# A change to a kernel

A Trainium2 kernel in Tile for eight cores. Each change is traced through the code before it is run; then its result is given, and at the end why.

## The inputs

From the reference program:

~~~python
kernel_name = 'mk_adaln_d1_jaxref_r4_7e2388'
~~~

The reference program's inputs, by name, type and shape, before any split over the cores:

~~~text
L0_attn_query: bfloat16 [4, 2048, 256]
L0_attn_Wq: bfloat16 [256, 256]
L0_attn_Wk: bfloat16 [256, 256]
L0_attn_Wv: bfloat16 [256, 256]
L0_attn_Wo: bfloat16 [256, 256]
L0_attn_lambda_q1: bfloat16 [8]
L0_attn_lambda_k1: bfloat16 [8]
L0_attn_lambda_q2: bfloat16 [8]
L0_attn_lambda_k2: bfloat16 [8]
L0_attn_subln_w: bfloat16 [16]
L0_ffn_weight: bfloat16 [256, 256]
L0_c: bfloat16 [4, 256]
L0_wmod: bfloat16 [256, 1536]
~~~

## The kernel

This version passes the check below.

~~~python
import contextlib
from collections import deque
import numpy as np
import concourse.bass as bass
from concourse import mybir
from concourse.libnrt import PhysicalAddress, get_dma_mask_from_physical, logical_to_physical_core_id
from concourse.masks import make_identity
F32 = mybir.dt.float32
BF16 = mybir.dt.bfloat16
I16 = mybir.dt.int16
I32 = mybir.dt.int32
AF = mybir.ActivationFunctionType
ALU = mybir.AluOpType
AX = mybir.AxisListType
LAMBDA_INIT = float(0.8 - 0.6 * np.exp(-0.3 * 12))
EPS = 1e-5
QSCALE = float(8 ** -0.5 * 128.0 * np.log2(np.e))
EXP_SCALE = float(np.log(2.0) / 128.0)
C0 = 2.015625
THETA = float(np.log2(0.33180817732757184))
T_BIAS = float(127 * 128 + 128.0 * THETA)
SUM_LO, SUM_HI = float(2.0 ** -60), float(2.0 ** 100)
def input_shard_spec():
    return {
        "L0_attn_query": (("core_a", "core_b"), None, None),
        "L0_c": (("core_a", "core_b"), None),
    }
def kernel(tc, ins, outs):
    nc = tc.nc
    out = outs[0]
    xq = ins["L0_attn_query"]
    pid = nc.partition_id()
    half = pid % 2
    with (
        tc.tile_pool(name="const", bufs=1) as cp,
        tc.tile_pool(name="work", bufs=2) as wp,
        tc.tile_pool(name="epool", bufs=8) as ep,
        tc.tile_pool(name="dpool", bufs=4) as dp,
        contextlib.ExitStack() as stack,
    ):
        PSUM = bass.MemoryType.PSUM
        nc.scalar.preload_act_table_set("natural_log_exp_and_others")
        x_t = [cp.tile([128, 8, 256], BF16, name=f"x{hx}") for hx in range(2)]
        wmod = cp.tile([128, 2, 1536], BF16, name="wmod")
        wmod_v = ins["L0_wmod"][:, :].rearrange("(o p) f -> p o f", p=128)
        cT = cp.tile([128, 2], BF16, name="cT")
        lamv = cp.tile([128, 4, 8], BF16, name="lamv")
        subrow = cp.tile([128, 16], BF16, name="subrow")
        def load_x(hx, j):
            src_off = half * 1024 if hx == 0 else (1 - half) * 1024
            xv = xq[0, bass.ds(src_off, 1024), :].rearrange("(p t) e -> p t e", p=128)
            nc.sync.dma_start(out=x_t[hx][:, 4 * j:4 * j + 4, :], in_=xv[:, 4 * j:4 * j + 4, :])
        def load_w(name, eng):
            t = cp.tile([128, 2, 256], BF16, name="n_" + name)
            eng.dma_start(out=t[:], in_=ins[name][:, :].rearrange("(o p) e -> p o e", p=128))
            return t
        nc.scalar.dma_start(out=cT[:], in_=ins["L0_c"][0, :].rearrange("(o p) -> p o", p=128),
                            allow_slow_non_contiguous=True)
        load_x(0, 0)
        wk_n = load_w("L0_attn_Wk", nc.sync)
        nc.sync.dma_start(out=wmod[:, :, 0:512], in_=wmod_v[:, :, 0:512])
        wq_n = load_w("L0_attn_Wq", nc.sync)
        wv_n = load_w("L0_attn_Wv", nc.sync)
        load_x(0, 1)
        load_x(1, 0)
        load_x(1, 1)
        for j, nm in enumerate(("q1", "k1", "q2", "k2")):
            nc.sync.dma_start(out=lamv[:, j, :],
                              in_=ins["L0_attn_lambda_" + nm][:].partition_broadcast(128))
        nc.sync.dma_start(out=subrow[:], in_=ins["L0_attn_subln_w"][:].partition_broadcast(128))
        nc.sync.dma_start(out=wmod[:, :, 512:1536], in_=wmod_v[:, :, 512:1536])
        wo_n = load_w("L0_attn_Wo", nc.sync)
        wf_n = load_w("L0_ffn_weight", nc.sync)
        ident = cp.tile([128, 128], BF16, name="ident")
        epsb = cp.tile([128, 1], F32, name="epsb")
        nc.gpsimd.memset(epsb[:], EPS)
        make_identity(nc, ident[:])
        mask4 = cp.tile([128, 4], F32, name="mask4")
        v_t = [cp.tile([128, 4, 16, 32], BF16, name=f"v{sc}") for sc in range(4)]
        v0_t = [cp.tile([128, 4, 16, 32], BF16, name=f"w{sc}") for sc in range(4)]
        ones = cp.tile([128, 128], F32, name="ones")
        onesb = cp.tile([128, 128], BF16, name="onesb")
        def v_pads(sc):
            for vt, one in ((v_t[sc], 1.0), (v0_t[sc], C0)):
                nc.gpsimd.memset(vt[:].bitcast(F32)[:, :, :, 8:16], 0.0)
                nc.gpsimd.memset(vt[:, :, :, 16:17], one)
        mod = cp.tile([128, 12], F32, name="mod")
        opc = cp.tile([128, 4], F32, name="opc")
        silu = cp.tile([128, 2], BF16, name="silu")
        kT = [cp.tile([128, 2, 512], BF16, name=f"kT{sc}") for sc in range(4)]
        qm = [cp.tile([128, 2, 4, 512], BF16, name=f"qm{t}") for t in range(2)]
        xTs = [cp.tile([128, 2, 512], BF16, name=f"xT{sc}") for sc in range(4)]
        qts = {}
        lnb = {}
        ps = {}
        def bank(name, tag="d", dt=F32):
            return ps["a"].tile([128, 512 if dt == F32 else 1024], dt, name=name, tag=tag)
        def rstd_of(dst, src, scale):
            nc.scalar.activation(dst, src, AF.Ln, bias=epsb[:, 0:1], scale=scale)
            nc.scalar.activation(dst, dst, AF.Exp, scale=-0.5)
        def mod_part(j0, j1, pmod):
            for j in range(j0, j1):
                for o in range(2):
                    nc.tensor.matmul(pmod[:, j:j + 1], lhsT=wmod[:, o, 128 * j:128 * j + 128],
                                     rhs=silu[:, o:o + 1], start=(o == 0), stop=(o == 1))
            nc.vector.tensor_copy(mod[:, j0:j1], pmod[:, j0:j1])
        def transpose_w(src, pt):
            for o in range(2):
                for e in range(2):
                    nc.tensor.transpose(pt[:, 256 * e + 128 * o:256 * e + 128 * o + 128],
                                        src[:, o, 128 * e:128 * e + 128], ident[:])
        def bn(sc, ts):
            if sc not in lnb:
                lnb[sc] = wp.tile([128, 4, 2], F32, name="mv")
            sts = [wp.tile([128, 6], F32, name="st", bufs=4) for t in ts]
            for t, st in zip(ts, sts):
                nc.vector.bn_stats(out=st[:], in_=x_t[sc // 2][:, (sc % 2) * 4 + t, :])
            for t, st in zip(ts, sts):
                nc.vector.bn_aggr(out=lnb[sc][:, t, :], in_=st[:])
        def ln_rstd(sc):
            mv = lnb[sc]
            rs = wp.tile([128, 4], F32, name="rs")
            rstd_of(rs[:], mv[:, :, 1], 1.0)
            lnb[sc] = (mv, rs)
        def ln_nmr(sc):
            mv, rs = lnb.pop(sc)
            nmr = wp.tile([128, 4], F32, name="nmr")
            nc.vector.scalar_tensor_tensor(out=nmr[:], in0=mv[:, :, 0], scalar=-1.0, in1=rs[:],
                                           op0=ALU.mult, op1=ALU.mult)
            return rs, nmr
        def ln_norm(sc, engs):
            rs, nmr = ln_nmr(sc)
            xh = wp.tile([128, 4, 256], BF16, name="xh")
            for t in range(4):
                engs[t].tensor_scalar(out=xh[:, t, :], in0=x_t[sc // 2][:, (sc % 2) * 4 + t, :],
                                      scalar1=rs[:, t:t + 1], scalar2=nmr[:, t:t + 1],
                                      op0=ALU.mult, op1=ALU.add)
            lnb[sc] = xh
        def x_tr(sc, px0, px1):
            xh = lnb.pop(sc)
            for e, px in ((0, px0), (1, px1)):
                for t in range(4):
                    nc.tensor.transpose(px[:, 128 * t:128 * t + 128], xh[:, t, 128 * e:128 * e + 128], ident[:])
        def x_affine(dst, px, e, k, on_act):
            if on_act:
                nc.scalar.activation(dst, px, AF.Identity, bias=mod[:, 3 * k + e:3 * k + e + 1],
                                     scale=opc[:, k + e:k + e + 1])
            else:
                nc.vector.tensor_scalar(out=dst, in0=px, scalar1=opc[:, k + e:k + e + 1],
                                        scalar2=mod[:, 3 * k + e:3 * k + e + 1], op0=ALU.mult, op1=ALU.add)
        def proj(dst, w, sc, f):
            for e in range(2):
                nc.tensor.matmul(dst, lhsT=w[:, 256 * e + 128 * f:256 * e + 128 * f + 128], rhs=xTs[sc][:, e, :],
                                 start=(e == 0), stop=(e == 1))
        def v_mm(pv, sc, tp):
            for t in range(2):
                for e in range(2):
                    nc.tensor.matmul(pv[:, 256 * t:256 * t + 256],
                                     lhsT=xTs[sc][:, e, 128 * (2 * tp + t):128 * (2 * tp + t) + 128],
                                     rhs=wvT[:, 256 * e:256 * e + 256], start=(e == 0), stop=(e == 1))
            return v_t[sc][:, 2 * tp:2 * tp + 2, :, 0:16], pv[:].rearrange("p (t h d) -> p t h d", t=2, d=16)
        def v0_of(sc):
            nc.gpsimd.tensor_scalar(out=v0_t[sc][:, :, :, 0:16], in0=v_t[sc][:, :, :, 0:16],
                                    scalar1=C0, scalar2=0.0, op0=ALU.mult, op1=ALU.add)
        def mask_q(eng, tch, c, i):
            eng.tensor_scalar(out=qm[tch][:, c, i, :], in0=qts[(tch, c)][:], scalar1=mask4[:, i:i + 1],
                              scalar2=0.0, op0=ALU.mult, op1=ALU.add)
        cf = cp.tile([128, 2], F32, name="cf")
        sg = cp.tile([128, 2], F32, name="sg")
        wkT = cp.tile([128, 512], BF16, name="wkT")
        wqT = cp.tile([128, 512], BF16, name="wqT")
        wvT = cp.tile([128, 512], BF16, name="wvT")
        pool_ops, vec_ops = nc.gpsimd, nc.vector
        ET = mybir.EngineType
        def manual():
            m = tc.manual_schedule(engines={ET.PE, ET.Activation, ET.DVE, ET.Pool})
            m.__enter__()
            return m
        order = [manual()]
        with tc.tile_pool(name="ps_p", bufs=1, space=PSUM) as pp:
            def pbank(name, dt=BF16):
                return pp.tile([128, 1024 if dt == BF16 else 512], dt, name=name)
            ptk, ptq, ptv = pbank("ptk"), pbank("ptq"), pbank("ptv")
            pmod = pbank("pmod0", F32)
            px0, px1 = pbank("px0"), pbank("px1")
            pk, pq = pbank("pk0", F32), pbank("pq0", F32)
            junk = cp.tile([128, 256], F32, name="junk")
            nc.vector.memset(junk[:], 0.0)
            def warm(n):
                for _ in range(n):
                    nc.tensor.matmul(pq[:], lhsT=junk[:, 0:64].bitcast(BF16), rhs=junk[:].bitcast(BF16),
                                     start=True, stop=True)
            warm(9)
            nc.vector.tensor_copy(cf[:], cT[:])
            nc.scalar.activation(sg[:], cf[:], AF.Exp, scale=-1.0)
            nc.vector.tensor_scalar(out=sg[:], in0=sg[:], scalar1=1.0, scalar2=3.0e38, op0=ALU.add, op1=ALU.min)
            nc.vector.reciprocal(out=sg[:], in_=sg[:])
            nc.vector.tensor_mul(silu[:], sg[:], cf[:])
            nc.vector.tensor_reduce(
                out=mask4[:], in_=ident[:].rearrange("p (r i d) -> p i r d", r=4, i=4),
                op=ALU.add, axis=AX.XY)
            nc.vector.tensor_scalar_mul(mask4[:], mask4[:], QSCALE)
            transpose_w(wk_n, ptk)
            nc.scalar.copy(wkT[:], ptk[:, 0:512])
            mod_part(0, 4, pmod)
            warm(6)
            bn(0, range(4))
            transpose_w(wq_n, ptq)
            ln_rstd(0)
            warm(4)
            ln_norm(0, (vec_ops, vec_ops, pool_ops, vec_ops))
            nc.vector.tensor_scalar_add(opc[:, 0:2], mod[:, 2:4], 1.0)
            nc.scalar.copy(wqT[:], ptq[:, 0:512])
            x_tr(0, px0, px1)
            x_affine(xTs[0][:, 0, :], px0[:, 0:512], 0, 0, False)
            x_affine(xTs[0][:, 1, :], px1[:, 0:512], 1, 0, True)
            proj(pk[:], wkT, 0, 0)
            proj(pq[:], wqT, 0, 0)
            nc.scalar.copy(kT[0][:, 0, :], pk[:])
            nc.vector.tensor_scalar_mul(qm[0][:, 0, 0, :], pq[:], mask4[:, 0:1])
            transpose_w(wv_n, ptv)
            nc.scalar.copy(wvT[:], ptv[:, 0:512])
            qts[(0, 0)] = wp.tile([128, 512], BF16, name="qt", bufs=4)
            nc.vector.tensor_copy(qts[(0, 0)][:], pq[:])
            v_pads(0)
            bn(1, range(4))
            every = cp.tile([128, 8, 1024], BF16, name="every")
        ps["a"] = stack.enter_context(tc.tile_pool(name="ps_a", bufs=1, space=PSUM, reuse_waits="tile"))
        ps_s = tc.tile_pool(name="ps_s", bufs=2, space=PSUM, reuse_waits="tile")
        ps["s"] = ps_s.__enter__()
        def prep_items(sc):
            def tr():
                px = bank("px", "d", BF16)
                x_tr(sc, px[:, 0:512], px[:, 512:1024])
                for e in range(2):
                    x_affine(xTs[sc][:, e, :], px[:, 512 * e:512 * e + 512], e, 0, False)
            def k0():
                pk = bank("pk")
                proj(pk[:], wkT, sc, 0)
                nc.vector.tensor_copy(kT[sc][:, 0, :], pk[:])
            return [tr, k0] + v_items(sc)
        def v_items(sc):
            def vv(tp):
                pv = bank("pv")
                nc.vector.tensor_copy(*v_mm(pv, sc, tp))
                if tp == 1:
                    v0_of(sc)
            return [lambda: vv(0), lambda: vv(1)]
        def k1(sc):
            pk = bank("pk")
            proj(pk[:], wkT, sc, 1)
            nc.vector.tensor_copy(kT[sc][:, 1, :], pk[:])
        def q_item(tch, c):
            pq = bank("pq")
            proj(pq[:], wqT, tch, c)
            qts[(tch, c)] = wp.tile([128, 512], BF16, name="qt", bufs=4)
            nc.vector.tensor_copy(qts[(tch, c)][:], pq[:])
        gate = cp.tile([128, 4], F32, name="gate")
        g_abs = cp.tile([128, 4], F32, name="g_abs")
        nlam = cp.tile([128, 1], F32, name="nlam")
        woT = cp.tile([128, 2, 256], BF16, name="woT")
        wfT = cp.tile([128, 2, 256], BF16, name="wfT")
        wo_s = cp.tile([128, 2, 256], BF16, name="wo_s")
        subs = cp.tile([128, 1], F32, name="subs")
        wabs = cp.tile([128, 2, 256], F32, name="wabs")
        wsum = cp.tile([128, 1], F32, name="wsum")
        wsc = cp.tile([128, 1], F32, name="wsc")
        hsc = cp.tile([128, 2], F32, name="hsc")
        gsc = cp.tile([128, 2], F32, name="gsc")
        tpos = cp.tile([128, 2, 256], BF16, name="tpos")
        tneg = cp.tile([128, 2, 256], BF16, name="tneg")
        def w_lam():
            lp = cp.tile([128, 2, 8], F32, name="lp")
            ls = cp.tile([128, 2], F32, name="ls")
            nc.vector.tensor_mul(lp[:, 0, :], lamv[:, 0, :], lamv[:, 1, :])
            nc.vector.tensor_mul(lp[:, 1, :], lamv[:, 2, :], lamv[:, 3, :])
            nc.vector.tensor_reduce(out=ls[:], in_=lp[:], op=ALU.add, axis=AX.X)
            nc.scalar.activation(ls[:], ls[:], AF.Exp)
            nc.vector.tensor_sub(nlam[:], ls[:, 1:2], ls[:, 0:1])
            nc.vector.tensor_scalar_add(nlam[:], nlam[:], -LAMBDA_INIT)
        def w_mod():
            mod_part(4, 12, bank("pmod"))
            nc.vector.tensor_scalar_add(opc[:, 2:4], mod[:, 8:10], 1.0)
        def w_gate():
            for k, j in ((0, 4), (2, 10)):
                g, ab = gate[:, k:k + 2], g_abs[:, k:k + 2]
                nc.vector.scalar_tensor_tensor(out=ab, in0=mod[:, j:j + 2], scalar=-1.0, in1=mod[:, j:j + 2],
                                               op0=ALU.mult, op1=ALU.max)
                nc.vector.tensor_scalar(out=g, in0=mod[:, j:j + 2], scalar1=0.0, scalar2=2.0,
                                        op0=ALU.is_ge, op1=ALU.mult)
            nc.vector.tensor_scalar_max(g_abs[:], g_abs[:], 0.25)
            nc.vector.scalar_tensor_tensor(out=gate[:], in0=gate[:], scalar=-1.0, in1=g_abs[:],
                                           op0=ALU.add, op1=ALU.mult)
        def w_sub():
            sel = cp.tile([128, 16], F32, name="sel")
            nc.vector.tensor_reduce(out=sel[:], in_=ident[:].rearrange("p (j d) -> p d j", d=16),
                                    op=ALU.add, axis=AX.X)
            nc.vector.tensor_mul(sel[:], sel[:], subrow[:])
            nc.vector.tensor_reduce(out=subs[:], in_=sel[:], op=ALU.add, axis=AX.X)
            nc.vector.tensor_scalar_mul(subs[:], subs[:], 1.0 - LAMBDA_INIT)
        def w_o1():
            for o in range(2):
                nc.vector.tensor_scalar_mul(wo_s[:, o, :], wo_n[:, o, :], gate[:, o:o + 1])
        def w_o2():
            pt = bank("pt", "d", BF16)
            transpose_w(wo_s, pt)
            nc.vector.tensor_scalar_mul(woT[:].rearrange("p e f -> p (e f)"), pt[:, 0:512], subs[:, 0:1])
        def w_f1():
            nc.vector.scalar_tensor_tensor(out=wabs[:], in0=wf_n[:], scalar=-1.0, in1=wf_n[:],
                                           op0=ALU.mult, op1=ALU.max)
        def w_f2():
            nc.vector.tensor_reduce(out=wsum[:], in_=wabs[:], op=ALU.add, axis=AX.XY)
        def w_f3():
            pws = bank("pws")
            nc.tensor.matmul(pws[:, 0:1], lhsT=ones[:], rhs=wsum[:], start=True, stop=True)
            nc.vector.tensor_scalar(out=wsc[:], in0=pws[:, 0:1], scalar1=1.0 / 65536.0, scalar2=EPS,
                                    op0=ALU.mult, op1=ALU.max)
            nc.vector.tensor_scalar_mul(hsc[:, 0:1], wsc[:], 0.5)
            nc.vector.tensor_scalar_mul(hsc[:, 1:2], wsc[:], -0.5)
            nc.vector.tensor_scalar_mul(gsc[:], gate[:, 2:4], wsc[:, 0:1])
        def w_f4():
            nc.vector.tensor_scalar(out=tpos[:], in0=wf_n[:], scalar1=hsc[:, 0:1], scalar2=None, op0=ALU.is_gt)
            nc.vector.tensor_scalar(out=tneg[:], in0=wf_n[:], scalar1=hsc[:, 1:2], scalar2=None, op0=ALU.is_lt)
        def w_f5():
            nc.vector.tensor_sub(tpos[:], tpos[:], tneg[:])
        def w_f6():
            for o in range(2):
                nc.vector.tensor_scalar_mul(tpos[:, o, :], tpos[:, o, :], gsc[:, o:o + 1])
        def w_f7():
            pt = bank("pt", "d", BF16)
            transpose_w(tpos, pt)
            nc.vector.tensor_copy(wfT[:].rearrange("p e f -> p (e f)"), pt[:, 0:512])
        def masks2(tch, c, i):
            mask_q(vec_ops, tch, c, i)
            mask_q(vec_ops, tch, c, i + 1)
        yt = [cp.tile([128, 4, 256], BF16, name=f"y{t}") for t in range(2)]
        x2 = cp.tile([128, 4, 256], F32, name="x2")
        an = cp.tile([128, 2, 16, 2, 16], BF16, name="an")
        aT = cp.tile([128, 2, 512], BF16, name="aT")
        recs = [cp.tile([128, 8, 16], F32, name=f"recs{t}") for t in range(2)]
        urgent, bg = deque(), deque()
        pair = {}
        def finish_group(tch, c, i, hf, av):
            nb = 16 if hf is None else 8
            bs = slice(0, 16) if hf is None else slice(8 * hf, 8 * hf + 8)
            ut = wp.tile([128, 16, 32], F32, name="ut", bufs=3)
            nc.vector.transpose(out=ut[:, 0:nb, :].rearrange("p b d -> p (b d)"), in_=av[:, 0:32 * nb])
            rec = recs[tch][:, 4 * c + i, bs]
            st = {}
            def even():
                nc.vector.reciprocal(out=rec, in_=ut[:, 0:nb, 16])
                pair[0] = wp.tile([128, 16, 16], F32, name="un0")
                nc.vector.tensor_mul(pair[0][:, 0:nb, :], ut[:, 0:nb, 0:16],
                                     rec.unsqueeze(2).to_broadcast([128, nb, 16]))
            def odd():
                nc.vector.reciprocal(out=rec, in_=ut[:, 0:nb, 16])
                un = wp.tile([128, 16, 16], F32, name="un1")
                nc.vector.scalar_tensor_tensor(out=un[:, 0:nb, :], in0=ut[:, 0:nb, 0:16], scalar=nlam[:, 0:1],
                                               in1=rec.unsqueeze(2).to_broadcast([128, nb, 16]),
                                               op0=ALU.mult, op1=ALU.mult)
                st["un"] = un
            def odd2():
                at = wp.tile([128, 16, 16], F32, name="at")
                nc.vector.tensor_add(at[:, 0:nb, :], pair[0][:, bs, :], st["un"][:, 0:nb, :])
                st["at"] = at[:, 0:nb, :]
            def odd3():
                sq = wp.tile([128, 16, 16], F32, name="sq", bufs=1)
                nc.vector.tensor_mul(sq[:, 0:nb, :], st["at"], st["at"])
                ms = wp.tile([128, 16], F32, name="ms")
                nc.vector.tensor_reduce(out=ms[:, 0:nb], in_=sq[:, 0:nb, :], op=ALU.add, axis=AX.X)
                st["ms"] = ms[:, 0:nb]
            def odd4():
                rstd_of(st["ms"], st["ms"], 1.0 / 16.0)
            def odd5():
                nc.vector.tensor_mul(an[:, c, bs, i // 2, :], st["at"],
                                     st["ms"].unsqueeze(2).to_broadcast([128, nb, 16]))
            def odd6():
                nc.vector.transpose(out=aT[:, c, 32 * bs.start:32 * bs.stop],
                                    in_=an[:, c, bs].rearrange("p b i d -> p (b i d)"))
            urgent.extend([even] if i % 2 == 0 else [odd, odd2, odd3, odd4, odd5] + ([odd6] if i == 3 else []))
        flags = [cp.tile([128, 1], I32, name=f"flag{t}") for t in range(2)]
        okc = cp.tile([128, 128], BF16, name="okc")
        oks = [cp.tile([128, 4], BF16, name=f"oks{t}") for t in range(2)]
        okrow = cp.tile([1, 256], BF16, name="okrow")
        oktot = cp.tile([1, 1], F32, name="oktot")
        ROWS_OK = 2 * 128.0 * 128.0 - 0.5
        def check_rows(tch, k, a, b):
            rv = recs[tch][:].rearrange("p g b -> p (g b)")[:, a:b]
            for bound, op in ((1.0 / SUM_HI, ALU.is_ge), (1.0 / SUM_LO, ALU.is_le)):
                nc.vector.tensor_scalar(out=okc[:, a:b], in0=rv, scalar1=bound, scalar2=None, op0=op, op1=ALU.add,
                                        accum_out=oks[tch][:, k:k + 1])
                k += 1
        def check_early():
            check_rows(0, 0, 0, 128)
            nc.sync.dma_start(out=okrow[0:1, :], in_=oks[0][:, 0:2])
        def check_early2():
            nc.vector.tensor_reduce(out=oktot[:], in_=okrow[:], op=ALU.add, axis=AX.X)
            nc.vector.tensor_scalar(out=flags[0][0:1, :], in0=oktot[:], scalar1=ROWS_OK, scalar2=None, op0=ALU.is_lt)
        def check_late(p):
            for k in range(4):
                nc.tensor.matmul(p[:, 0:1], lhsT=onesb[:], rhs=oks[1][:, k:k + 1], start=(k == 0), stop=(k == 3))
            nc.vector.tensor_scalar(out=flags[1][:], in0=p[:, 0:1], scalar1=ROWS_OK, scalar2=None, op0=ALU.is_lt)
        def guarded(tch, sp, dd):
            coef = cp.tile([128, 2], F32, name=f"coef{tch}")
            m4 = cp.tile([128, 4], F32, name=f"m4_{tch}")
            nmx = cp.tile([128, 1], F32, name=f"nmx{tch}")
            rc = cp.tile([128, 2, 16], F32, name=f"rc{tch}")
            zero = cp.tile([128, 32], BF16, name=f"zero{tch}")
            dg = [t[:].bitcast(F32).rearrange("p e f -> p (e f)") for t in xTs]
            flat = wmod[:].rearrange("p o f -> p (o f)")
            kc, qg = flat[:, 0:2048], flat[:, 2048:2560]
            qs, ks, vs = (flat[:, 2560 + 128 * k:2688 + 128 * k] for k in range(3))
            vg = x_t[1][:].rearrange("p t e -> p (t e)").rearrange("p (s r d) -> p s r d", s=16, r=4)
            ebs = [t[:].rearrange("p e f -> p (e f)") for t in (wo_s, tpos, tneg)]
            ut = wabs[:].rearrange("p e f -> p (e f)").rearrange("p (b d) -> p b d", d=32)
            un, at, sq = (t[:].bitcast(F32).rearrange("p o e -> p (o e)").rearrange("p (b d) -> p b d", d=16)
                          for t in (wk_n, wq_n, wv_n))
            nc.vector.memset(coef[:, 0:1], 1.0)
            nc.vector.tensor_copy(coef[:, 1:2], nlam[:])
            nc.vector.memset(zero[:], 0.0)
            with tc.For_i(0, 2) as c, tc.For_i(0, 2) as ii:
                for sc in range(4):
                    nc.vector.tensor_copy(kc[:, 512 * sc:512 * sc + 512],
                                          kT[sc][:].rearrange("p c s -> p (c s)")[:, bass.ds(c * 512, 512)])
                    for r in range(4):
                        nc.vector.tensor_copy(
                            vg[:, 4 * sc:4 * sc + 4, r, :],
                            v_t[sc][:].rearrange("p s h d -> p s (h d)")[:, :, bass.ds(c * 256 + ii * 32 + 64 * r, 32)])
                nc.vector.memset(at, 0.0)
                with tc.For_i(0, 2) as j:
                    nc.vector.tensor_copy(qg, qm[tch][:].rearrange("p c i t -> p (c i t)")[
                        :, bass.ds(c * 2048 + ii * 1024 + j * 512, 512)])
                    with tc.For_i(0, 4) as tt:
                        nc.vector.tensor_copy(qs, qg[:, bass.ds(tt * 128, 128)])
                        for r in range(4):
                            rows = slice(32 * r, 32 * r + 32)
                            for sc in range(4):
                                nc.tensor.matmul(sp[sc % 3], lhsT=qs[rows, :], rhs=kc[rows, 512 * sc:512 * sc + 512],
                                                 start=True, stop=True)
                                nc.vector.tensor_reduce(out=m4[:, sc:sc + 1], in_=sp[sc % 3], op=ALU.max, axis=AX.X)
                            nc.vector.tensor_reduce(out=nmx[:], in_=m4[:], op=ALU.max, axis=AX.X, negate=True)
                            nc.vector.tensor_scalar_mul(dg[r][:, bass.ds(tt * 128, 128)], ident[:], nmx[:, 0:1])
                    for r in range(4):
                        nc.tensor.matmul(dd[32 * r:32 * r + 32, :], lhsT=zero[:], rhs=qg, start=True, stop=False,
                                         skip_group_check=True)
                    with tc.For_i(0, 16) as s:
                        nc.vector.tensor_copy(ks, kc[:, bass.ds(s * 128, 128)])
                        nc.vector.tensor_copy(vs, vg[:, bass.ds(s, 1), :, :].rearrange("p s r d -> p (s r d)"))
                        for r in range(4):
                            rows = slice(32 * r, 32 * r + 32)
                            p, eb = sp[r % 3], ebs[r % 3]
                            nc.tensor.matmul(p, lhsT=ks[rows, :], rhs=qg[rows, :],
                                             start=True, stop=False)
                            nc.tensor.matmul(p, lhsT=ones[:], rhs=dg[r], start=False, stop=True)
                            nc.scalar.activation(eb, p, AF.Exp, scale=EXP_SCALE)
                            nc.tensor.matmul(dd[rows, :], lhsT=vs[:, 32 * r:32 * r + 32],
                                             rhs=eb, start=False, stop=False, skip_group_check=True)
                    for r in range(4):
                        nc.tensor.matmul(dd[32 * r:32 * r + 32, :], lhsT=zero[:], rhs=qg, start=False, stop=True,
                                         skip_group_check=True)
                    nc.vector.transpose(out=ut.rearrange("p b d -> p (b d)"), in_=dd)
                    nc.vector.reciprocal(out=rc[:, 0, :], in_=ut[:, :, 16])
                    nc.vector.tensor_scalar_mul(rc[:, 0, :], rc[:, 0, :], coef[:, bass.ds(j, 1)])
                    nc.vector.tensor_mul(un, ut[:, :, 0:16], rc[:, 0, :].unsqueeze(2).to_broadcast([128, 16, 16]))
                    nc.vector.tensor_add(at, at, un)
                nc.vector.tensor_mul(sq, at, at)
                nc.vector.tensor_reduce(out=rc[:, 1, :], in_=sq, op=ALU.add, axis=AX.X)
                rstd_of(rc[:, 1, :], rc[:, 1, :], 1.0 / 16.0)
                nc.vector.tensor_mul(an[:, bass.ds(c, 1), :, bass.ds(ii, 1), :].rearrange("p c b i d -> p (c b) (i d)"),
                                     at, rc[:, 1, :].unsqueeze(2).to_broadcast([128, 16, 16]))
            for c in range(2):
                nc.vector.transpose(out=aT[:, c, :], in_=an[:, c].rearrange("p b i d -> p (b i d)"))
        def epi_items(tch):
            mv = {}
            def po(t):
                p = bank("po")
                for k in range(2):
                    for e in range(2):
                        nc.tensor.matmul(p[:, 256 * k:256 * k + 256],
                                         lhsT=aT[:, e, 128 * (t + k):128 * (t + k) + 128], rhs=woT[:, e, :],
                                         start=(e == 0), stop=(e == 1))
                nc.vector.tensor_tensor(out=x2[:, t:t + 2, :], in0=p[:].rearrange("p (t f) -> p t f", t=2),
                                        in1=x_t[0][:, 4 * tch + t:4 * tch + t + 2, :], op=ALU.add)
            def stats(t):
                if t == 0:
                    mv["mv"] = wp.tile([128, 4, 2], F32, name="mv")
                st = wp.tile([128, 6], F32, name="st", bufs=4)
                nc.vector.bn_stats(out=st[:], in_=x2[:, t, :])
                nc.vector.bn_aggr(out=mv["mv"][:, t, :], in_=st[:])
            def scal():
                lnb["x2"] = mv["mv"]
                ln_rstd("x2")
            def scal2():
                mv["rs"], mv["nmr"] = ln_nmr("x2")
                mv["xh"] = wp.tile([128, 4, 256], BF16, name="xh")
            def norm(t):
                nc.vector.tensor_scalar(out=mv["xh"][:, t, :], in0=x2[:, t, :],
                                        scalar1=mv["rs"][:, t:t + 1], scalar2=mv["nmr"][:, t:t + 1],
                                        op0=ALU.mult, op1=ALU.add)
            def tr():
                lnb["x2"] = mv["xh"]
                px = bank("px", "d", BF16)
                x_tr("x2", px[:, 0:512], px[:, 512:1024])
                mv["xT"] = wp.tile([128, 2, 512], BF16, name="xT", bufs=1)
                for e in range(2):
                    x_affine(mv["xT"][:, e, :], px[:, 512 * e:512 * e + 512], e, 2, False)
            def pf(t):
                p = bank("pf")
                for k in range(2):
                    for e in range(2):
                        nc.tensor.matmul(p[:, 256 * k:256 * k + 256],
                                         lhsT=mv["xT"][:, e, 128 * (t + k):128 * (t + k) + 128], rhs=wfT[:, e, :],
                                         start=(e == 0), stop=(e == 1))
                nc.vector.tensor_tensor(out=yt[tch][:, t:t + 2, :], in0=p[:].rearrange("p (t f) -> p t f", t=2),
                                        in1=x2[:, t:t + 2, :], op=ALU.add)
            return ([(2, lambda: po(0)), (1, lambda: po(2))] + [(0, lambda t=t: stats(t)) for t in range(4)]
                    + [(0, scal), (0, scal2)] + [(0, lambda t=t: (norm(t), norm(t + 1))) for t in (0, 2)]
                    + [(1, tr), (1, lambda: pf(0)), (1, lambda: pf(2))])
        def epi_last(tch, pt, accs):
            pxs = [pt.tile([128, 1024], BF16, name=f"pxl{t}") for t in range(2)]
            mv = cp.tile([128, 4, 2], F32, name="mvl")
            rs = cp.tile([128, 4], F32, name="rsl")
            nmr = cp.tile([128, 4], F32, name="nmrl")
            xh = wp.tile([128, 4, 256], BF16, name="xh")
            xT = wp.tile([128, 2, 512], BF16, name="xT", bufs=1)
            def part(t, e, start, stop):
                nc.tensor.matmul(accs[t], lhsT=aT[:, e, 128 * t:128 * t + 128], rhs=woT[:, e, :],
                                 start=start, stop=stop)
            def early(ts):
                for t in ts:
                    nc.tensor.matmul(accs[t], lhsT=ident[:], rhs=x_t[0][:, 4 * tch + t, :], start=True, stop=False)
                    part(t, 0, False, False)
            def z(ts):
                for t in ts:
                    part(t, 1, False, True)
            def a(t):
                st = wp.tile([128, 6], F32, name="st", bufs=4)
                nc.vector.bn_stats(out=st[:], in_=accs[t])
                nc.vector.bn_aggr(out=mv[:, t, :], in_=st[:])
                rstd_of(rs[:, t:t + 1], mv[:, t, 1:2], 1.0)
            def b(t):
                nc.vector.scalar_tensor_tensor(out=nmr[:, t:t + 1], in0=mv[:, t, 0:1], scalar=-1.0,
                                               in1=rs[:, t:t + 1], op0=ALU.mult, op1=ALU.mult)
                nc.scalar.activation(xh[:, t, :], accs[t], AF.Identity, bias=nmr[:, t:t + 1],
                                     scale=rs[:, t:t + 1])
                for e in range(2):
                    nc.tensor.transpose(pxs[t % 2][:, 128 * e:128 * e + 128],
                                        xh[:, t, 128 * e:128 * e + 128], ident[:])
            def c(t):
                for e in range(2):
                    x_affine(xT[:, e, 128 * t:128 * t + 128], pxs[t % 2][:, 128 * e:128 * e + 128], e, 2, e == 1)
                for e in range(2):
                    nc.tensor.matmul(accs[t], lhsT=xT[:, e, 128 * t:128 * t + 128], rhs=wfT[:, e, :],
                                     start=False, stop=(e == 1), skip_group_check=True)
            def d(t):
                nc.scalar.copy(yt[tch][:, t, :], accs[t])
            def tail_pair():
                for t in (2, 3):
                    st = wp.tile([128, 6], F32, name="st", bufs=4)
                    nc.vector.bn_stats(out=st[:], in_=accs[t])
                    nc.vector.bn_aggr(out=mv[:, t, :], in_=st[:])
                rstd_of(rs[:, 2:4], mv[:, 2:4, 1], 1.0)
            def tail_pair2():
                for t in (2, 3):
                    nc.vector.tensor_scalar(out=xh[:, t, :], in0=accs[t], scalar1=mv[:, t, 0:1],
                                            scalar2=rs[:, t:t + 1], op0=ALU.subtract, op1=ALU.mult)
                    for e in range(2):
                        nc.tensor.transpose(pxs[t % 2][:, 128 * e:128 * e + 128],
                                            xh[:, t, 128 * e:128 * e + 128], ident[:])
                c(2)
                c(3)
                d(2)
                nc.vector.tensor_copy(yt[tch][:, 3, :], accs[3])
            return early, z, tail_pair, tail_pair2, (a, b, c, d), [px[:].bitcast(F32) for px in pxs]
        def opened(pieces):
            return tc.collective(replica_groups=[list(range(8))], shared_outs=[every[:]], sems=pieces,
                                 alternate_barrier_sems=True)
        def send(tch, pieces, cm):
            w = 4 // pieces
            with contextlib.ExitStack() as closing:
                cc, cm = cm
                closing.push(cm.__exit__)
                for arm in tc.SwitchCoreId([ET.Pool]):
                    rank = arm.logical % 8
                    phys = [logical_to_physical_core_id(arm.logical - rank + r, arm.node_id_4 & 1, trn_type="TRN2")
                            for r in range(8)]
                    masks = [get_dma_mask_from_physical(phys[r], phys[0]) for r in range(8)]
                    if rank:
                        pa = PhysicalAddress.from_phys(phys[0], node_id=arm.node_id_4)
                        for h in range(pieces):
                            cc.remote_dma(every[:, rank, 256 * w * h:256 * w * h + 256 * w],
                                          yt[tch][:, w * h:w * h + w, :].rearrange("p t f -> p (t f)"),
                                          remote_sem=cc.sems[h], pid=pa.pnc, routing_id=pa.rid,
                                          dma_engine_mask=masks[rank])
                    else:
                        cc.wait_entry_barrier(synchronizes=[])
                        for h in range(pieces):
                            cc.wait_inc(cc.sems[h], sum(m.bit_count() for m in masks[1:]),
                                        acquire=[every[:, 1:8, 256 * w * h:256 * w * h + 256 * w]])
            ov = out[:, :, :].rearrange("b (h p t) f -> p (b h) t f", h=2, p=128)
            def own(h):
                t0 = 4 * tch + w * h
                nc.sync.dma_start(out=ov[:, 0, t0:t0 + w, :], in_=yt[tch][:, w * h:w * h + w, :])
            def others(h):
                t0 = 4 * tch + w * h
                nc.sync.dma_start(out=ov[:, 1:8, t0:t0 + w, :],
                                  in_=every[:, 1:8, 256 * w * h:256 * w * h + 256 * w]
                                  .rearrange("p r (t f) -> p r t f", t=w))
            for h0 in range(0, pieces, 2):
                for fn in (own, others):
                    for h in (h0, h0 + 1):
                        fn(h)
        def run_guarded(tch, sp, dd, then=None):
            unsafe = nc.values_load(flags[tch][0:1, 0:1], min_val=0, max_val=1)
            with tc.If(unsafe > 0):
                guarded(tch, sp, dd)
                if then:
                    then()
        steps = []
        first = [(s, r) for s in range(16) for r in range(4)]
        for j in range(0, 64, 3):
            steps.append(((0, 0, 0, None), first[j:j + 3], None))
        n_first = len(steps)
        groups = [(tch, c, i, None) for tch in range(2) for c in range(2) for i in range(4)][1:-1]
        groups += [(1, 1, 3, hf) for hf in range(2)]
        LAST = groups[-1]
        todo = {}
        def next_step(with_dve):
            if not todo:
                if not groups:
                    return None
                key = groups.pop(0)
                ns = 16 if key[3] is None else 8
                dve = deque((s, (s + 1) % 4 if key == LAST else key[2]) for s in range(ns))
                if key == LAST:
                    for _ in range(3):
                        dve.pop()
                act = deque((s, r) for s in range(ns) for r in range(4) if (s, r) not in dve)
                todo.update(key=key, act=act, dve=dve)
            act, dve = todo["act"], todo["dve"]
            mine = [act.popleft() for _ in range(min(3, len(act)))]
            while len(mine) < 3 and dve:
                mine.append(dve.popleft())
            step = (todo["key"], mine, dve.popleft() if with_dve and dve else None)
            if not act and not dve:
                todo.clear()
            return step
        LAG = 6
        ex = {}
        dve_t = {}
        avs = {}
        left = {}
        ready = {}
        def halves(key, s):
            hf = key[3]
            if hf is None:
                return [(s, slice(0, 512), slice(0, 512))]
            return [(2 * s + k, slice(256 * k, 256 * k + 256), slice(256 * hf, 256 * hf + 256)) for k in range(2)]
        def s_mm(dst, key, s, r):
            tch, c, i, _ = key
            for st, cols, toks in halves(key, s):
                nc.tensor.matmul(dst[:, cols],
                                 lhsT=kT[st // 4][32 * r:32 * r + 32, c, 128 * (st % 4):128 * (st % 4) + 128],
                                 rhs=qm[tch][32 * r:32 * r + 32, c, i, toks], start=True, stop=True)
        def act_scores(n):
            key, items, dv = steps[n]
            sp = ps["s"].tile([128, 3, 512], F32, name="sp", tag="s")
            for k, (s, r) in enumerate(items):
                s_mm(sp[:, k, :], key, s, r)
            return sp
        def act_exp(n, sp):
            m = len(steps[n][1])
            et = ep.tile([128, 3, 512], BF16, name="et")
            nc.scalar.activation(et[:, 0:m, :], sp[:, 0:m, :], AF.Exp, scale=EXP_SCALE)
            ex[n] = et
        def dve_scores(n):
            key, items, dv = steps[n]
            sd = bank("sd")
            s_mm(sd[:], key, *dv)
            return sd
        def dve_exp(n, sd):
            if "t" not in dve_t:
                dve_t["t"] = dp.tile([128, 2, 512], I16, name="ti", bufs=2)
                dve_t["who"] = []
            k = len(dve_t["who"])
            dve_t["who"].append(n)
            nc.vector.tensor_scalar(out=dve_t["t"][:, k, :], in0=sd[:], scalar1=T_BIAS, scalar2=0.0,
                                    op0=ALU.add, op1=ALU.max)
            return k == 1 or (steps[n][0] == LAST and not todo.get("dve"))
        def dve_powers(on_dve):
            ti, who = dve_t.pop("t"), dve_t.pop("who")
            m = len(who)
            fi = dp.tile([128, 2, 512], I16, name="fi", bufs=2)
            nc.vector.tensor_scalar(out=fi[:, 0:m, :], in0=ti[:, 0:m, :], scalar1=0x7F, scalar2=0x3F80,
                                    op0=ALU.bitwise_and, op1=ALU.bitwise_or)
            gi = dp.tile([128, 2, 512], I16, name="gi")
            qq = dp.tile([128, 2, 512], BF16, name="qq")
            def square(eng):
                eng.tensor_tensor(out=qq[:, 0:m, :], in0=ti[:, 0:m, :].bitcast(BF16),
                                  in1=fi[:, 0:m, :].bitcast(BF16), op=ALU.mult)
            if on_dve:
                square(nc.vector)
            nc.vector.tensor_scalar(out=gi[:, 0:m, :], in0=ti[:, 0:m, :], scalar1=0x7F80, scalar2=None,
                                    op0=ALU.bitwise_and)
            if not on_dve:
                square(nc.gpsimd)
            for d, n in enumerate(who):
                dve_t[n] = (gi[:, d, :].bitcast(BF16), qq[:, d, :])
        dve_t.update(pool_busy=-1)
        def av_mm(n, s, r, lhs, rhs, more=False):
            key = steps[n][0]
            tch, c, i, hf = key
            if key not in avs:
                avs[key] = bank("av", "a")
                left[key] = [16 if hf is None else 8] * 4
            first = left[key][r] == (16 if hf is None else 8) and not more
            if not more:
                left[key][r] -= 1
            stop = left[key][r] == 0 and (more or lhs is v_t)
            parts = halves(key, s)
            for k, (st, cols, toks) in enumerate(parts):
                nc.tensor.matmul(avs[key][32 * r:32 * r + 32, 0:cols.stop - cols.start],
                                 lhsT=lhs[st // 4][:, st % 4, (16 * c + 4 * r + i) // 2, :],
                                 rhs=rhs[:, cols], start=first and k == 0, stop=stop and k == len(parts) - 1)
        def av_act(n):
            for k, (s, r) in enumerate(steps[n][1]):
                av_mm(n, s, r, v_t, ex[n][:, k, :])
            del ex[n]
        def av_dve(n):
            if steps[n][2] is not None:
                g, qv = dve_t.pop(n)
                av_mm(n, *steps[n][2], v0_t, g)
                av_mm(n, *steps[n][2], v_t, qv, True)
        def av_done(n):
            key = steps[n][0]
            if left[key] == [0] * 4:
                left[key] = None
                finish_group(*key, avs[key])
                if key == (0, 1, 3, None):
                    bg.extend([(0, check_early)] + [(0, lambda: None)] * 2 + [(0, check_early2)]
                              + [(0, lambda: None)] * 2 + [(3, None)])
                    bg.extend(epi_items(0))
                    bg.append((0, send0))
        def send0():
            dve_t["pool_busy"] = now[0] + 8
            cm = opened(2)
            send(0, 2, (cm.__enter__(), cm))
        now = [0]
        P, V = pool_ops, vec_ops
        p1, p2, p3 = prep_items(1), prep_items(2), prep_items(3)
        v0i = v_items(0)
        def bn_at(sc, t):
            return lambda: bn(sc, (t,))
        def rstd_at(sc):
            return lambda: ln_rstd(sc)
        def norm_at(sc):
            return lambda: ln_norm(sc, (P, P, P, P))
        slot = [
            [rstd_at(1), bn_at(2, 0), v0i[0]],
            [norm_at(1), bn_at(2, 1), v0i[1], lambda: v_pads(1)],
            [bn_at(2, 2), lambda: k1(0)],
            [bn_at(2, 3), p1[0]],
            [bn_at(3, 0), p1[1]],
            [rstd_at(2), bn_at(3, 1), p1[2], lambda: v_pads(2)],
            [norm_at(2), bn_at(3, 2), p1[3]],
            [bn_at(3, 3), lambda: k1(1)],
            [p2[0]],
            [rstd_at(3), p2[1], lambda: v_pads(3)],
            [norm_at(3), p2[2]],
            [p2[3]],
            [lambda: k1(2), lambda: mask_q(V, 0, 0, 1)],
            [p3[0]],
            [p3[1]],
            [p3[2]],
            [p3[3]],
            [lambda: k1(3), lambda: mask_q(V, 0, 0, 2)],
            [lambda: q_item(0, 1), lambda: mask_q(V, 0, 0, 3)],
            [lambda: q_item(1, 0), lambda: (nc.gpsimd.memset(ones[:], 1.0), nc.gpsimd.memset(onesb[:], 1.0))],
            [lambda: q_item(1, 1), lambda: nc.gpsimd.memset(every[:].bitcast(F32), 0.0)],
            [],
        ]
        bg.append((0, w_lam))
        for i in (0, 2):
            bg.append((0, lambda i=i: masks2(0, 1, i)))
        bg.extend([(1, w_mod), (0, w_gate), (0, w_sub), (0, w_o1), (1, w_o2), (0, w_f1), (0, w_f2), (1, w_f3),
                   (0, w_f4), (0, w_f5), (0, w_f6), (1, w_f7)])
        for c in range(2):
            for i in (0, 2):
                bg.append((0, lambda c=c, i=i: masks2(1, c, i)))
        act_at, dve_at = {}, {}
        ends = set()
        def plan(n):
            if n >= n_first and not todo:
                ends.add(n + LAG)
            lag = 2 if n < n_first else LAG
            if steps[n][0] == LAST:
                state.setdefault("last", n)
                act_at.setdefault(n + max(2, LAG - (n - state["last"]) // 2), []).append(n)
            else:
                act_at.setdefault(n + lag, []).append(n)
            dve_at.setdefault(n + lag, []).append(n)
        def avs_of(n):
            for m in act_at.pop(n, []):
                av_act(m)
            for m in dve_at.pop(n, []):
                av_dve(m)
                av_done(m)
        state = {}
        n = 0
        while True:
            if n >= n_first:
                soon = [k for k, _ in list(bg)[0:2]]
                head = soon[0] if soon else 0
                wants = (head == 1 and not state.get("free")) or (head == 2 and not urgent)
                wants = wants and n not in ends and n + 1 not in ends
                step = next_step(not wants)
                if step is None:
                    break
                steps.append(step)
            plan(n)
            now[0] = n
            sp = act_scores(n)
            free = n > n_first and steps[n - 1][2] is None
            sd = dve_scores(n - 1) if n > n_first and not free else None
            act_exp(n, sp)
            busy = dve_exp(n - 1, sd) if sd is not None else False
            avs_of(n)
            if busy:
                near_end = todo.get("key", LAST) == LAST and len(todo.get("dve", ())) < 5 and not groups
                dve_powers(near_end or n <= dve_t["pool_busy"])
            if n < n_first:
                for fn in slot[n]:
                    fn()
            elif not busy:
                if bg and bg[0][0] == 3:
                    bg.popleft()
                    sp3 = ps["s"].tile([128, 3, 512], F32, name="sp", tag="s")
                    run_guarded(0, [sp3[:, k, :] for k in range(3)], bank("gd")[:])
                elif free and bg and bg[0][0]:
                    bg.popleft()[1]()
                elif urgent:
                    for _ in range(2 if steps[n][0] == LAST else 1):
                        if urgent:
                            urgent.popleft()()
                elif bg and not bg[0][0]:
                    bg.popleft()[1]()
            state["free"] = n >= n_first and steps[n][2] is None
            n += 1
        n_steps = n
        ps_s.__exit__(None, None, None)
        pt = stack.enter_context(tc.tile_pool(name="ps_t", bufs=1, space=PSUM, reuse_waits="tile"))
        if steps[n_steps - 1][2] is not None:
            dve_exp(n_steps - 1, dve_scores(n_steps - 1))
        if "t" in dve_t:
            dve_powers(True)
        assert not bg
        accs = [pt.tile([128, 512], F32, name=f"acc{t}")[:, 0:256] for t in range(4)]
        early, z, tail_pair, tail_pair2, stages, scratch = epi_last(1, pt, accs)
        a, b, c, d = stages
        def redo():
            early(range(4))
            z((0, 1))
            for fn in stages:
                for t in (0, 1):
                    fn(t)
        def take(k):
            for _ in range(k):
                urgent.popleft()()
        cm1 = opened(4)
        cm1 = (cm1.__enter__(), cm1)
        take(len(urgent))
        avs_of(n_steps)
        early((0, 1))
        z((0, 1))
        a(0)
        a(1)
        for n in range(n_steps + 1, n_steps + LAG + 1):
            avs_of(n)
        check_rows(1, 0, 0, 120)
        assert len(urgent) == 6
        early((2, 3))
        b(0)
        b(1)
        take(1)
        check_rows(1, 2, 120, 128)
        take(3)
        check_late(bank("pc"))
        c(0)
        c(1)
        take(2)
        d(0)
        d(1)
        run_guarded(1, scratch + [bank("ga", "a")[:]], bank("gd")[:], redo)
        z((2, 3))
        tail_pair()
        tail_pair2()
        order[0].__exit__(None, None, None)
        send(1, 4, cm1)
~~~

## The check

Each version is built for the chip and then run in the instruction-level simulator with its race detector on. The run must end, and the outputs must be finite and agree with the reference within bounds. A version can fail by a data race, a semaphore race, a deadlock, NaN or inf, wrong values, a read of memory that it has not written, or a refusal by the build. The simulator fills memory that was never written with NaN and refuses most reads of bytes that still belong to an earlier tile. Tile gives a tile its slot at its first write; tiles of one tag take their slots in the order in which the code first writes them, while other ready work may be reordered; a deadlock over slots is found when the kernel is built. The race detector takes semaphore waits and drains, with what follows from them, as order. Queue order serves between TensorE's matmuls and transposes, except in the row-tile case below; on another engine it does not order a compute instruction's write after an earlier compute instruction's read, whatever the distance. It also counts as data races, when nothing orders them, two engines on one PSUM bank and 32-partition quadrant, reads included; two matmuls from different row tiles of one tiling mode into one bank and quadrant; and two Pool instructions in which different Q7 cores both read or both write the same 16 partitions, the cores being counted from each operand's start partition. A wait on an engine's compute instruction covers its earlier compute instructions. Most reads of SBUF or PSUM bytes last written under another tensor's name are refused, padding included.

## Change 1, to the kernel above

~~~diff
--- before.py
+++ after.py
@@ -79,6 +79,8 @@
         v_t = [cp.tile([128, 4, 16, 32], BF16, name=f"v{sc}") for sc in range(4)]
         v0_t = [cp.tile([128, 4, 16, 32], BF16, name=f"w{sc}") for sc in range(4)]
         ones = cp.tile([128, 128], F32, name="ones")
+        zero = cp.tile([128, 32], BF16, name="zero")
+        wfill = cp.tile([128, 512], BF16, name="wfill")
         onesb = cp.tile([128, 128], BF16, name="onesb")
         def v_pads(sc):
             for vt, one in ((v_t[sc], 1.0), (v0_t[sc], C0)):
@@ -405,7 +407,6 @@
             m4 = cp.tile([128, 4], F32, name=f"m4_{tch}")
             nmx = cp.tile([128, 1], F32, name=f"nmx{tch}")
             rc = cp.tile([128, 2, 16], F32, name=f"rc{tch}")
-            zero = cp.tile([128, 32], BF16, name=f"zero{tch}")
             dg = [t[:].bitcast(F32).rearrange("p e f -> p (e f)") for t in xTs]
             flat = wmod[:].rearrange("p o f -> p (o f)")
             kc, qg = flat[:, 0:2048], flat[:, 2048:2560]
@@ -417,7 +418,6 @@
                           for t in (wk_n, wq_n, wv_n))
             nc.vector.memset(coef[:, 0:1], 1.0)
             nc.vector.tensor_copy(coef[:, 1:2], nlam[:])
-            nc.vector.memset(zero[:], 0.0)
             with tc.For_i(0, 2) as c, tc.For_i(0, 2) as ii:
                 for sc in range(4):
                     nc.vector.tensor_copy(kc[:, 512 * sc:512 * sc + 512],
@@ -731,6 +731,10 @@
                 g, qv = dve_t.pop(n)
                 av_mm(n, *steps[n][2], v0_t, g)
                 av_mm(n, *steps[n][2], v_t, qv, True)
+            elif n >= n_first and any(left.get(steps[n][0]) or ()):
+                r = max(range(4), key=lambda r: left[steps[n][0]][r])
+                nc.tensor.matmul(avs[steps[n][0]][32 * r:32 * r + 32, 0:512], lhsT=zero[:], rhs=wfill[:],
+                                 start=False, stop=False)
         def av_done(n):
             key = steps[n][0]
             if left[key] == [0] * 4:
@@ -739,12 +743,16 @@
                 if key == (0, 1, 3, None):
                     bg.extend([(0, check_early)] + [(0, lambda: None)] * 2 + [(0, check_early2)]
                               + [(0, lambda: None)] * 2 + [(3, None)])
-                    bg.extend(epi_items(0))
+                    items = epi_items(0)
+                    bg.extend(items[:-3] + [(0, open0)] + items[-3:])
                     bg.append((0, send0))
         def send0():
-            dve_t["pool_busy"] = now[0] + 8
+            dve_t["pool_busy"] = now[0] + 2
+            send(0, 2, cm0.pop())
+        cm0 = []
+        def open0():
             cm = opened(2)
-            send(0, 2, (cm.__enter__(), cm))
+            cm0.append((cm.__enter__(), cm))
         now = [0]
         P, V = pool_ops, vec_ops
         p1, p2, p3 = prep_items(1), prep_items(2), prep_items(3)
@@ -775,7 +783,7 @@
             [p3[3]],
             [lambda: k1(3), lambda: mask_q(V, 0, 0, 2)],
             [lambda: q_item(0, 1), lambda: mask_q(V, 0, 0, 3)],
-            [lambda: q_item(1, 0), lambda: (nc.gpsimd.memset(ones[:], 1.0), nc.gpsimd.memset(onesb[:], 1.0))],
+            [lambda: q_item(1, 0), lambda: (nc.gpsimd.memset(ones[:], 1.0), nc.gpsimd.memset(onesb[:], 1.0), nc.gpsimd.memset(zero[:], 0.0), nc.gpsimd.memset(wfill[:], 0.0))],
             [lambda: q_item(1, 1), lambda: nc.gpsimd.memset(every[:].bitcast(F32), 0.0)],
             [],
         ]
~~~

### Trace

1. Hunks in order.
 - Two constants are added in `cp`: `zero` [128,32] BF16 (64 B per partition) and `wfill` [128,512] BF16 (1 KiB).
 - `guarded` loses its own `zero{tch}` tiles and their DVE memsets.
 - `av_dve` gains an `elif`: a matmul of zeros into `avs[key][32r:32r+32, 0:512]`, tag `a`, `start=False, stop=False`.
 - `send0` is split: `open0` opens the collective three items earlier, and `pool_busy` becomes `now+2`.
 - `slot[19]` gains Pool memsets of `zero` and `wfill`.

2. Who writes `zero` and `wfill` before their first read? The memsets run in the slot of n=19. Any filler needs `n >= n_first`. `range(0, 64, 3)` has 22 entries, so n_first=22, and with LAG 6 no filler comes before n=28. `guarded` comes later still. Both tiles are written whole and under their own names, and Tile supplies the Pool-to-PE wait. This closes. The removed DVE memsets carried no other wait that is needed.

3. Operand legality of the filler: lhsT [128,32] and rhs [128,512] are BF16 in SBUF, and the output is 32 partitions × 512 fp32, one bank. K is 128, like `av_mm` with `lhs[...][:, ..., :]`, so both use the full row tile and TensorE queue order serves between them. SBUF growth is about 1 KiB.

4. Is the filler's quadrant always inside an open group? `r` is the index with the greatest `left`. If its group has begun, `left[r] > 0` means it has not stopped, and adding zero changes nothing. If `left[r]` is still 16, no `start=True` matmul has written that quadrant of this tile. So the question is whether the first step of a group can lack a DVE item, since that item's row `key[2]` is the only one absent from the act items.

5. First trips. Group (0,0,1) begins at n=22 with head `w_lam` (code 0), so it has DVE. Pops: w_lam at 22, `even` at 23, masks at 25 and 27. Head `w_mod` has code 1, so step 28 has no DVE; w_mod pops at 29. w_gate, w_sub and w_o1 pop at 30, 32 and 34; step 35 has no DVE. The 48 act items fill 22..37, and two leftover DVE items form step 38. For m=28 `left[1]` is the maximum, but row 1 began with step 22, so that filler is harmless. For m=38, `av_act` runs first and zeroes `left`, so no filler is issued.

6. Group (0,0,2) starts at 39 with DVE (head w_f2); step 40 has none (w_f3). It covers 39..54 plus 55. Group (0,0,3) starts at 56 with DVE (head w_f6); step 57 has none (w_f7). It covers 56..71 plus 72. In both, the dve row began one step before the filler. These close too.

7. From 73 only code-0 items remain, so groups last 16 steps each: (0,1,0) 73..88, (0,1,1) 89..104, (0,1,2) 105..120, (0,1,3) 121..136, (1,0,0) 137..152, (1,0,1) 153..168. The exp pairing from step 73 makes odd n busy from 75 on; pops happen at even n.

8. Group (0,1,3) finishes at n=136+6=142. `urgent` gets six items, popped at 142, 144, 146, 148, 150, 152. `bg` holds check_early, two blanks, check_early2, two blanks, `(3, None)`, then `(2, po(0))`. Pops: check_early 154, blank 156; at 158 group (1,0,0) finishes and its `even` goes first; blank 160, check_early2 162, blanks 164 and 166, `(3, None)` at 168.

9. At n=169 the head is `(2, po)`, `urgent` is empty, and `ends` has 158 and 174 but neither 169 nor 170. So `wants` is True and `next_step(False)` is called. Step 168 emptied `todo`, so this is the first step of (1,0,2): act items (0,0), (0,1), (0,3), and `None` for DVE.

10. At n=175, `avs_of` runs `av_act(169)`. It makes a new `bank("av", "a")` and starts quadrants 0, 1 and 3, leaving `left=[15,15,16,15]`. Then `av_dve(169)` takes the `elif`: `any` is true, r=2, and the filler goes to partitions 64..95 with `start=False`. Nobody has written that quadrant of this tile.

11. What does that matmul do? The Trainium skill's PSUM page says that a matmul without `first_mm` accumulates where the written bit is set and overwrites where it is clear, and that `first_mm` clears only the quadrants it writes. `ps_a` has `bufs=1`, so tag `a` reuses the bank of the previous `av`, whose matmuls set all 512 columns of quadrant 2. The starts in quadrants 0, 1 and 3 do not clear those bits. The filler therefore reads and adds to the bytes of (1,0,1)'s tile.

12. Would the numbers be harmed? The next real item of row 2 has `left[2]==16`, hence `first=True`, and overwrites. The result would be right on the chip. The check, though, refuses most reads of bytes that still belong to an earlier tile, and the accumulation is such a read. The filler also lacks `skip_group_check`, which `c(t)` passes when it adds outside an open group; what that check would say is not printed.

13. The halves: the filler writes 512 columns where half groups use 256, but `finish_group` reads only `av[:, 0:256]`. In LAST, steps without DVE have their `dve_at` at last+11 or later; act items end by last+10, `left` is then None, and no filler is issued.

14. `open0` sits before `tr`, after `(3, None)`, so no `If` falls between opening and sending; `cm0.pop()` finds its one entry. `cm1` opens after `send0` has closed. `pool_busy` only moves `square` between engines, and Tile orders either. No fault shows there.

15. Weighing: the deciding event is the filler at n=175 into quadrant 2 of a fresh `av` tile, certain from the Python schedule. It should be met as a read of an earlier tile's PSUM data. A builder refusal over the missing start is the second possibility, and a pass is possible if that accumulation is tolerated.

Verdict before the run: it reads memory that it has not written, or goes out of bounds (chance of passing: 14 in 100).

### Result

The version read memory that it had not written, or went out of bounds.

~~~text
concourse.bass_interp.WorkerFailure: Worker process crashed during simulation: 1 (exit code 1), 2 (exit code 1), 3 (exit code 1), 4 (exit code 1), 5 (exit code 1), 6 (exit code 1), 7 (exit code 1), 8 (exit code 1)
Worker 1 raised RuntimeError: Attempt to read data for psum tensor av_3687 (id: 368) accessed memory that's potentially conflicting with
- av_3212 (line 99, id: 333)
(The other workers' errors are in this exception's `raised`, and on stderr.)
~~~

## Trying a fix

Steps 10 to 12 found it: id 368 is the fresh av_3687; av_3212 (line 99, id 333) held the tag `a` bank before it. The filler must take a begun row. Its columns 256 to 511 in half groups, passed over by step 13, are the same slip.

~~~diff
--- before.py
+++ after.py
@@ -733,7 +733,11 @@
                 av_mm(n, *steps[n][2], v_t, qv, True)
             elif n >= n_first and any(left.get(steps[n][0]) or ()):
-                r = max(range(4), key=lambda r: left[steps[n][0]][r])
-                nc.tensor.matmul(avs[steps[n][0]][32 * r:32 * r + 32, 0:512], lhsT=zero[:], rhs=wfill[:],
-                                 start=False, stop=False)
+                key = steps[n][0]
+                full = 16 if key[3] is None else 8
+                begun = [r for r in range(4) if 0 < left[key][r] < full]
+                if begun:
+                    r = max(begun, key=lambda r: left[key][r])
+                    nc.tensor.matmul(avs[key][32 * r:32 * r + 32, 0:32 * full], lhsT=zero[:],
+                                     rhs=wfill[:, 0:32 * full], start=False, stop=False)
         def av_done(n):
             key = steps[n][0]
~~~

A row with `0 < left < full` has had its start and not its stop, and `32 * full` columns are exactly those the group writes, so each filler adds zero to written bytes of its own tile. At n=175 row 0 is taken. No memory is added. What remains is a fault that the stop hid, most likely around the collective opened by `open0` or the moved `square` work; their order shows none. Chance of passing: 84 in 100.

The patched version passed the check.

The pass confirms that a filler confined to begun rows is accepted; the patched version was not run on a chip. It cures the fault: the filler at n=175 moves from row 2 to row 0 and no order is added. The width `32 * full` was not tested alone, and by the schedule no filler meets a half group. Nor are columns 256 to 511 of a half group the same slip, as the text before the run says: a row's `start=True` clears the written bits over the whole bank in its quadrant, so on a chip a later filler would overwrite those columns with zeros and read nothing of them. Letting `wants` hold only while `todo` is non-empty would be another place to mend.

## Why change 1 failed

The rule comes from the check: most reads of bytes that still belong to an earlier tile are refused, and a matmul with `start=False` on set bits reads the bytes to which it adds. Before the change every matmul into an `av` tile was an item of `av_mm`, whose `first` gave each quadrant its start.

On a chip (not run) zeros would be added to stale data. Row 2's first real item then has `first` true and overwrites, as the Trainium skill's PSUM page describes for `first_mm`. Only the checker objects.

The trace in hindsight. Steps 8 to 11 decided it; the recount confirms n=168, 169 and 175, `ends` with 158 and 174, and r=2. Three phrases fail. Step 7: "From 73 only code-0 items remain". The four mask items pop at 59, 63, 65 and 67, so `bg` is empty from 67 until 142; the 16-step groups are unaffected. Step 7 also has odd n busy "from 75 on". That holds only through 169: steps 169 and 170 both lack a DVE item, because the head `(2, po(0))` is still there at n=170, so n=171 is not busy. Step 4's row `key[2]` does not hold for `LAST`, whose DVE items take row `(s + 1) % 4`; no filler is issued there.

The result settles two doubts of step 15. Accumulating onto the earlier tile is not tolerated, and the missing start drew no builder refusal. The filler of the patched version also lacks `skip_group_check` and passes.

To carry over. When a `start=False` filler matmul is added to a reused PSUM tile, check at every step that issues one that its quadrant has already had a `start=True` write in this tile, especially on the first step of a group that omits one row.
